# A change to a kernel

A Trainium2 kernel in Tile for eight cores. Each change is traced through the code before it is run; then its result is given, and at the end why.

## The inputs

From the reference program:

~~~python
kernel_name = 'mk_adj_preln_d2_adj_r2_bf4812'
~~~

The reference program's inputs, by name, type and shape, before any split over the cores:

~~~text
x: bfloat16 [8192, 128]
adj: bfloat16 [8192, 8192]
L0_gnn_h: bfloat16 [8192, 128]
L1_gnn_W_msg: bfloat16 [128, 128]
L1_gnn_b_msg: bfloat16 [128]
L1_gnn_W_ih: bfloat16 [384, 128]
L1_gnn_W_hh: bfloat16 [384, 128]
L1_gnn_b_ih: bfloat16 [384]
L1_gnn_b_hh: bfloat16 [384]
~~~

## The kernel

This version passes the check below.

~~~python
from concourse import mybir
import concourse.bass as bass
BF = mybir.dt.bfloat16
F32 = mybir.dt.float32
ACT = mybir.ActivationFunctionType
ALU = mybir.AluOpType
ENG = mybir.EngineType
CORES = ("core_a", "core_b", "hbm")
def input_shard_spec():
    return {"adj": (CORES, None), "x": (CORES, None), "L0_gnn_h": (CORES, None)}
def kernel(tc, ins, outs):
    nc = tc.nc
    adj, x, h = ins["adj"], ins["x"], ins["L0_gnn_h"]
    out = outs[0]
    def rows(ap):
        return ap.rearrange("(p t) f -> p (t f)", t=8)
    adj_v = adj.rearrange("(m b e) (R q k) -> b R e q m k", m=128, b=4, e=2, R=8, q=4)
    out_v = out.rearrange("(R p t) f -> p R (t f)", R=8, p=128, t=8)
    with (
        tc.sbuf_pool(name="big", bufs=1) as big,
        tc.sbuf_pool(name="land", bufs=7) as land,
        tc.sbuf_pool(name="const", bufs=1) as cp,
        tc.sbuf_pool(name="work", bufs=2) as wp,
        tc.sbuf_pool(name="gates", bufs=1) as gp,
        tc.psum_pool(name="psl1", bufs=1) as psl1,
        tc.psum_pool(name="psl0", bufs=2) as psl0,
        tc.psum_pool(name="psg", bufs=1) as psg,
        tc.psum_pool(name="pst", bufs=2) as pst,
    ):
        T = [big.tile([128, 32, 256], F32, name=f"T{b}") for b in range(4)]
        H0 = [big.tile([128, 8, 256], BF, name=f"H0_{k}") for k in range(4)]
        M1 = [big.tile([128, 8, 128], BF, name=f"M1_{t}") for t in range(8)]
        PIECES = [(0, slice(0, 128)), (1, slice(0, 128)), (2, slice(0, 128)), (3, slice(0, 64)), (3, slice(64, 128))]
        Y = [H0[b] for b in range(4)]
        xo = cp.tile([128, 8, 128], BF, name="xo")
        x_rows = rows(x)
        for k in range(2):
            nc.sync.dma_start(
                out=xo[:, 4 * k : 4 * k + 4, :].rearrange("p t f -> p (t f)"), in_=x_rows[:, 512 * k : 512 * k + 512]
            )
        ho = cp.tile([128, 8, 128], BF, name="ho")
        h0 = cp.tile([128, 8, 128], BF, name="h0")
        eps = cp.tile([128, 1], F32, name="eps")
        warm = cp.tile([128, 1], F32, name="warm")
        def stats(src, n, tag):
            st = wp.tile([128, n, 6], F32, name=f"st{tag}")
            mv = wp.tile([128, n, 2], F32, name=f"mv{tag}")
            for t in range(n):
                nc.vector.bn_stats(out=st[:, t, :], in_=src[:, t, :])
            for t in range(n):
                nc.vector.bn_aggr(out=mv[:, t, :], in_=st[:, t, :])
            return mv
        with (
            tc.collective(
                replica_groups=[list(range(8))], shared_outs=[t[:] for t in H0 + M1], sems=17
            ) as cc,
            tc.manual_schedule(engines={ENG.PE, ENG.DVE, ENG.Activation, ENG.Pool}),
        ):
            def gather(k, dst, src):
                n = cc.remote_dma_broadcast_einops(dst, src, remote_sem=cc.sems[k], repeat="R p c -> S p R c")
                cc.wait_inc(cc.sems[k], n, acquire=[dst])
            def load(k):
                t, R = divmod(k, 8)
                b, e = divmod(t, 2)
                A = land.tile([128, 4, 256], BF, name="A")
                nc.sync.dma_start(out=A[:], in_=adj_v[b, R, e])
                nc.vector.transpose(
                    out=T[b][:, 4 * R : 4 * R + 4, 128 * e : 128 * e + 128].rearrange("p c (r s) -> p s c r", s=4),
                    in_=A[:].rearrange("p s k -> p (s k)").bitcast(F32).rearrange("p (s r c) -> p s c r", s=4, c=4),
                )
            nc.vector.memset(eps[:], 1e-5)
            nc.vector.memset(warm[:], 1.0)
            nc.scalar.activation(warm[:], warm[:], ACT.Sqrt)
            def ln0_stats(k):
                mv = stats(xo[:, 2 * k : 2 * k + 2, :], 2, f"a{k}")
                sd = wp.tile([128, 2], F32, name=f"sd{k}")
                nc.scalar.activation(sd[:], mv[:, :, 1], ACT.Sqrt, bias=eps[:])
                return mv, sd
            def ln0_apply(k, mv, sd):
                rs = wp.tile([128, 2], F32, name=f"rs{k}")
                nc.vector.reciprocal(out=rs[:], in_=sd[:])
                hk = h0[:, 2 * k : 2 * k + 2, :]
                if k % 2 == 0:
                    for t in range(2):
                        nc.vector.tensor_scalar(
                            out=hk[:, t, :], in0=xo[:, 2 * k + t, :], scalar1=mv[:, t, 0:1], scalar2=rs[:, t : t + 1],
                            op0=ALU.subtract, op1=ALU.mult,
                        )
                    nc.vector.tensor_scalar_max(out=hk, in0=hk, scalar1=0.0)
                else:
                    nn = wp.tile([128, 2], F32, name=f"nn{k}")
                    nc.vector.scalar_tensor_tensor(
                        out=nn[:], in0=mv[:, :, 0], scalar=-1.0, in1=rs[:], op0=ALU.mult, op1=ALU.mult
                    )
                    for t in range(2):
                        nc.scalar.activation(
                            hk[:, t, :], xo[:, 2 * k + t, :], ACT.Relu, bias=nn[:, t : t + 1], scale=rs[:, t : t + 1]
                        )
                gather(k, H0[k][:], hk.rearrange("p t f -> p (t f)"))
            s0, s1 = ln0_stats(0), ln0_stats(1)
            ln0_apply(0, *s0)
            s2 = ln0_stats(2)
            ln0_apply(1, *s1)
            s3 = ln0_stats(3)
            ln0_apply(2, *s2)
            ln0_apply(3, *s3)
            nc.scalar.activation(warm[:], warm[:], ACT.Sigmoid)
            wn = cp.tile([128, 8, 128], BF, name="wn")
            wt = cp.tile([128, 8, 128], BF, name="wt")
            bias = cp.tile([128, 4], F32, name="bias")
            idf = cp.tile([128, 128], F32, name="idf")
            idb = cp.tile([128, 128], BF, name="idb")
            nc.gpsimd.memset(idf[:], 0.0)
            nc.gpsimd.affine_select(
                out=idf[:], in_=idf[:], compare_op=ALU.not_equal, fill=1.0, base=0,
                pattern=[[-1, 128]], channel_multiplier=1,
            )
            nc.gpsimd.memset(wn[:, 7, :], 0.0)
            def side_loads(k):
                if k == 5:
                    nc.sync.dma_start(out=wn[:, 0, :], in_=ins["L1_gnn_W_msg"][:, :])
                if k in (8, 32):
                    lo = 512 * (k // 32)
                    nc.sync.dma_start(
                        out=ho[:].rearrange("p t f -> p (t f)")[:, lo : lo + 512], in_=rows(h)[:, lo : lo + 512]
                    )
                if k == 46:
                    nc.sync.dma_start(out=wn[:, 1:4, :], in_=ins["L1_gnn_W_ih"].rearrange("(t p) f -> p t f", p=128))
                    nc.sync.dma_start(out=wn[:, 4:7, :], in_=ins["L1_gnn_W_hh"].rearrange("(t p) f -> p t f", p=128))
                    nc.sync.dma_start(out=wn[0:3, 7, :], in_=ins["L1_gnn_b_ih"].rearrange("(o p) -> o p", o=3))
                    nc.sync.dma_start(out=wn[3:6, 7, :], in_=ins["L1_gnn_b_hh"].rearrange("(o p) -> o p", o=3))
                    nc.sync.dma_start(out=wn[6:7, 7, :], in_=ins["L1_gnn_b_msg"].rearrange("(o p) -> o p", o=1))
            wmT = wt[:, 0, :]
            wihT = [wt[:, 1 + i, :] for i in range(3)]
            whhT = [wt[:, 4 + i, :] for i in range(3)]
            bcol = cp.tile([128, 7], F32, name="bcol")
            b_r, b_z = bias[:, 0:1], bias[:, 1:2]
            b_in, b_hn, b_msg = bcol[:, 2:3], bcol[:, 5:6], bcol[:, 6:7]
            def weight_transposes(ts):
                for t in ts:
                    tp = pst.tile([128, 512], F32, name="tp")
                    tpb = tp[:].bitcast(BF)[:, 0:128]
                    nc.tensor.transpose(tpb, wn[:, t, :], idb[:])
                    if t < 7:
                        nc.scalar.copy(out=wt[:, t, :], in_=tpb)
                    else:
                        nc.scalar.copy(out=bcol[:], in_=tpb[:, 0:7])
                if 7 in ts:
                    nc.gpsimd.tensor_add(out=bias[:, 0:2], in0=bcol[:, 0:2], in1=bcol[:, 3:5])
            base = cp.tile([128, 8, 128], F32, name="base")
            x1 = base
            h1 = cp.tile([128, 8, 128], BF, name="h1")
            h1T = cp.tile([128, 8, 128], BF, name="h1T")
            acc1t = [psl1.tile([128, 512], F32, name=f"acc1_{b}") for b in range(2)]
            acc1 = [acc1t[b % 2][:, (b // 2) * 256 : (b // 2) * 256 + 256] for b in range(4)]
            def adjT(b, R, c, e):
                return T[b][:, 4 * R + c, :].bitcast(BF).rearrange("p (i e)->p i e", e=2)[:, :, e]
            def l0_mm(t, R, acc, js):
                b, e = divmod(t, 2)
                for j in js:
                    nc.tensor.matmul(
                        acc[:, 0:128], lhsT=adjT(b, R, j // 2, j % 2)[:, e * 128 : e * 128 + 128],
                        rhs=H0[j // 2][:, R, (j % 2) * 128 : (j % 2) * 128 + 128],
                        start=(R == 0 and j == 0), stop=(R == 7 and j == 7), skip_group_check=True,
                    )
            mhalf = cp.tile([128, 1], F32, name="mhalf")
            nc.gpsimd.memset(mhalf[:], -0.5)
            def post(t, acc):
                xt = x1[:, t, :]
                nc.vector.scalar_tensor_tensor(
                    out=xt, in0=acc[:, 0:128], scalar=0.9, in1=xt, op0=ALU.mult, op1=ALU.add
                )
                mv = stats(x1[:, t : t + 1, :], 1, "b")
                ve = wp.tile([128, 1], F32, name="ve")
                nc.vector.tensor_scalar_add(out=ve[:], in0=mv[:, 0, 1:2], scalar1=1e-5)
                rp = wp.tile([128, 1], F32, name="rp")
                nc.gpsimd.tensor_tensor(out=rp[:], in0=ve[:], in1=mhalf[:], op=ALU.pow)
                nm = wp.tile([128, 1], F32, name="nm")
                nc.vector.tensor_scalar_mul(out=nm[:], in0=mv[:, 0, 0:1], scalar1=-1.0)
                nn = wp.tile([128, 1], F32, name="nn")
                nc.gpsimd.tensor_mul(out=nn[:], in0=nm[:], in1=rp[:])
                nc.scalar.activation(h1[:, t, :], xt, ACT.Relu, bias=nn[:], scale=rp[:])
            def m_tr(t):
                tp = pst.tile([128, 512], F32, name="tp")
                tpb = tp[:].bitcast(BF)[:, 0:128]
                nc.tensor.transpose(tpb, h1[:, t, :], idb[:])
                nc.scalar.copy(out=h1T[:, t, :], in_=tpb)
            def m_mm(t):
                mp = pst.tile([128, 512], F32, name="tp")
                nc.tensor.matmul(mp[:, 0:128], lhsT=h1T[:, t, :], rhs=wmT, start=True, stop=True)
                m = wp.tile([128, 128], BF, name="m")
                nc.scalar.copy(out=m[:], in_=mp[:, 0:128])
                gather(4 + t, M1[t][:], m[:])
            opened = set()
            def l1_mm(t, b, half, ps=slice(0, 128), last=False):
                c, e = divmod(t, 2)
                o = acc1[b].rearrange("f (e p) -> f e p", e=2)[:, :, ps]
                for R in range(4 * half, 4 * half + 4):
                    nc.tensor.matmul(
                        o, lhsT=M1[t][:, R, :], rhs=adjT(b, R, c, e).rearrange("k (e p) -> k e p", e=2)[:, :, ps],
                        start=(b % 2 not in opened), stop=(last and R == 4 * half + 3), skip_group_check=True,
                    )
                    opened.add(b % 2)
            def gru_pre(i):
                b, ps = PIECES[i]
                n = ps.stop - ps.start
                pool, names = (psg, ("ga", "gb")) if i % 2 == 0 else (psl0, ("acc0", "acc0"))
                ga, gb = [pool.tile([128, 512], F32, name=nm) for nm in names]
                hT = h1T[:, 2 * b : 2 * b + 2, ps]
                g = [
                    gt[:, o : o + 2 * n].rearrange("f (e p) -> f e p", e=2)
                    for gt, o in ((ga, 0), (ga, 2 * n), (gb, 0), (gb, 2 * n))
                ]
                nc.tensor.matmul(g[0], lhsT=whhT[0], rhs=hT, start=True, stop=False, skip_group_check=True)
                nc.tensor.matmul(g[1], lhsT=whhT[1], rhs=hT, start=False, stop=False, skip_group_check=True)
                nc.tensor.matmul(g[3], lhsT=whhT[2], rhs=hT, start=True, stop=True, skip_group_check=True)
                return g, hT
            def l1_msg(i):
                b, ps = PIECES[i]
                msg = wp.tile([128, 2, ps.stop - ps.start], BF, name=f"msg{ps.start}_{ps.stop}")
                nc.scalar.activation(
                    msg[:], acc1[b].rearrange("f (e p) -> f e p", e=2)[:, :, ps], ACT.Relu, bias=b_msg
                )
                return msg
            def l1_gates(i, g, hT, msg):
                b, ps = PIECES[i]
                for k in (0, 2, 1):
                    nc.tensor.matmul(g[k], lhsT=wihT[k], rhs=msg[:], start=False, stop=True, skip_group_check=True)
                r, z, zc, n2, nn = [
                    gp.tile([128, 2, 128], F32, name=nm)[:, :, ps] for nm in ("gr", "gz", "gzc", "gn2", "gnn")
                ]
                zh, p1 = zhp[i % 2]
                nc.scalar.activation(r, g[0], ACT.Sigmoid, bias=b_r)
                nc.vector.scalar_tensor_tensor(out=n2, in0=g[3], scalar=b_hn, in1=r, op0=ALU.add, op1=ALU.mult)
                nc.scalar.activation(z, g[1], ACT.Sigmoid, bias=b_z)
                nc.vector.tensor_add(out=n2, in0=n2, in1=g[2])
                nc.scalar.activation(nn, n2, ACT.Tanh, bias=b_in)
                nc.vector.tensor_scalar(out=zc, in0=z, scalar1=-1.0, scalar2=1.0, op0=ALU.mult, op1=ALU.add)
                nc.vector.tensor_mul(out=zh[:, :, ps], in0=z, in1=hT)
                nc.vector.tensor_mul(out=p1[:, :, ps], in0=nn, in1=zc)
                return zh, p1
            def l1_out(i, zh, p1):
                b, ps = PIECES[i]
                tp = pst.tile([128, 512], F32, name="tp")
                for k, s in enumerate((zh, p1)):
                    for e in range(2):
                        nc.tensor.matmul(
                            tp[:, e * 128 : e * 128 + 128], lhsT=s[:, e, :], rhs=idb[:],
                            start=(k == 0 and e == 0), stop=(k == 1), skip_group_check=True,
                        )
                yb = wp.tile([128, 2, 128], BF, name="yb")
                nc.vector.tensor_add(
                    out=yb[ps], in0=tp[ps, 0:256].rearrange("p (t f) -> p t f", t=2), in1=x1[ps, 2 * b : 2 * b + 2, :]
                )
                gather(12 + i, Y[b][ps], yb[ps].rearrange("p t f -> p (t f)"))
                nc.sync.dma_start(out=out_v[ps, :, 256 * b : 256 * b + 256], in_=Y[b][ps])
            zhp = [[cp.tile([128, 2, 128], BF, name=f"{nm}{k}") for nm in ("zh", "p1")] for k in range(2)]
            for pair in zhp:
                for z in pair:
                    nc.gpsimd.memset(z[:], 0.0)
            ahead = list(range(64))
            def load_to(k):
                while ahead and ahead[0] <= k:
                    side_loads(ahead[0])
                    load(ahead.pop(0))
            LEAD = [2, 2, 3, 3, 4, 4, 4, 4]
            UNIT = 0.53
            units = [(t, b, half) for b in range(4) for t in range(8) for half in range(2)]
            now, ready = 12.0, {}
            def arrive(k):
                return 23.2 + 0.8 * (k - 5) + (k >= 8) * 0.4 + (k >= 32) * 0.4 + (k >= 46) * 1.2 + 0.73 * max(0, k // 8 - 1)
            def fill_unit():
                for u in units:
                    t, b, half = u
                    if t < 7 and ready.get(t, 1e9) <= now and arrive(16 * b + 8 + 4 * half + 3) <= now:
                        units.remove(u)
                        l1_mm(*u)
                        return True
                return False
            load_to(2)
            nc.vector.tensor_copy(out=idb[:], in_=idf[:])
            load_to(4)
            accs, pending = {}, []
            def run_pending():
                nonlocal now
                for p in list(pending):
                    if p[0] <= now:
                        pending.remove(p)
                        p[1](*p[2:])
                        now += 0.07
            HEAD = 6
            for t in range(8):
                acc = psl0.tile([128, 512], F32, name="acc0")
                if t == 0:
                    load_to(HEAD)
                    for q in range(4):
                        for R in range(HEAD):
                            l0_mm(0, R, acc, (2 * q, 2 * q + 1))
                            now += 0.14
                    weight_transposes([0])
                    now = max(now, arrive(HEAD))
                for R in range(8):
                    if t == 0 and R < HEAD:
                        continue
                    k = 8 * t + R
                    load_to(k + LEAD[t])
                    while now < arrive(k):
                        run_pending()
                        if fill_unit():
                            now += UNIT
                        else:
                            now += 0.1
                    run_pending()
                    if k == 54:
                        weight_transposes(range(1, 8))
                    l0_mm(t, R, acc, range(8))
                    now += UNIT
                    if R == 6:
                        nc.vector.scalar_tensor_tensor(
                            out=base[:, t, :], in0=ho[:, t, :], scalar=0.1, in1=xo[:, t, :], op0=ALU.mult, op1=ALU.add
                        )
                post(t, acc)
                done = max(now, arrive(min(63, 8 * t + 7 + LEAD[t])) - 0.4)
                pending.append((done + 2.6, m_tr, t))
                pending.append((done + 3.2, m_mm, t))
                ready[t] = done + 8.5
            while now < ready[7]:
                run_pending()
                if fill_unit():
                    now += UNIT
                else:
                    now += 0.1
            print("left", len(units), now, ready)
            for p in pending:
                p[1](*p[2:])
            rest = [u for u in units if u[0] < 7]
            blocks = [[u for u in rest if u[1] == b] for b in range(3)]
            blocks += [[u + (PIECES[i][1],) for u in rest if u[1] == 3] for i in (3, 4)]
            now = 0.0
            msgs, pre, st, t_msg, t_gate, t_free = {}, {}, {}, {}, {}, [0.0, 0.0]
            n_last = n_gate = n_out = 0
            while n_out < 5:
                if n_out < n_gate and t_gate[n_out] <= now:
                    l1_out(n_out, *st[n_out])
                    n_out += 1
                    now += 0.3
                elif n_gate < n_last and n_gate - n_out < 2 and t_msg[n_gate] <= now and t_free[n_gate % 2] <= now:
                    i = n_gate
                    st[i] = l1_gates(i, *gru_pre(i), msgs[i])
                    now += 0.8 if i < 3 else 0.4
                    t_gate[i] = now + (3.2 if i < 3 else 2.4)
                    t_free[i % 2] = t_gate[i] - 0.6
                    n_gate += 1
                elif n_last < 5 and not blocks[n_last] and n_last - n_gate < 2:
                    i = n_last
                    b, ps = PIECES[i]
                    for half in range(2):
                        l1_mm(7, b, half, ps, half == 1)
                    now += 1.06 if i < 3 else 0.54
                    msgs[i] = l1_msg(i)
                    t_msg[i] = now + 0.6
                    n_last += 1
                else:
                    todo = [q for q in blocks if q]
                    if todo:
                        u = todo[0].pop(0)
                        l1_mm(*u)
                        now += 0.53 if len(u) == 3 else 0.27
                    else:
                        now += 0.1
~~~

## The check

Each version is built for the chip and then run in the instruction-level simulator with its race detector on. The run must end, and the outputs must be finite and agree with the reference within bounds. A version can fail by a data race, a semaphore race, a deadlock, NaN or inf, wrong values, a read of memory that it has not written, or a refusal by the build. The simulator fills memory that was never written with NaN and refuses most reads of bytes that still belong to an earlier tile. Tile gives a tile its slot at its first write; tiles of one tag take their slots in the order in which the code first writes them, while other ready work may be reordered; a deadlock over slots is found when the kernel is built.

## Change 1, to the kernel above

~~~diff
--- before.py
+++ after.py
@@ -54,7 +54,7 @@
             tc.collective(
                 replica_groups=[list(range(8))], shared_outs=[t[:] for t in H0 + M1], sems=17
             ) as cc,
-            tc.manual_schedule(engines={ENG.PE, ENG.DVE, ENG.Activation, ENG.Pool}),
+            tc.manual_schedule(engines={ENG.PE, ENG.DVE, ENG.Activation, ENG.Pool, ENG.SP}),
         ):
             def gather(k, dst, src):
                 n = cc.remote_dma_broadcast_einops(dst, src, remote_sem=cc.sems[k], repeat="R p c -> S p R c")
@@ -263,12 +263,13 @@
                 while ahead and ahead[0] <= k:
                     side_loads(ahead[0])
                     load(ahead.pop(0))
-            LEAD = [2, 2, 3, 3, 4, 4, 4, 4]
+            LEAD = [1, 2, 2, 3, 3, 3, 3, 3]
             UNIT = 0.53
             units = [(t, b, half) for b in range(4) for t in range(8) for half in range(2)]
             now, ready = 12.0, {}
             def arrive(k):
-                return 23.2 + 0.8 * (k - 5) + (k >= 8) * 0.4 + (k >= 32) * 0.4 + (k >= 46) * 1.2 + 0.73 * max(0, k // 8 - 1)
+                late = 0.4 * (k >= 8) + 0.4 * (k >= 32) + 1.2 * (k >= 46) + 0.73 * max(0, k // 8 - 1)
+                return 25.1 + 0.794 * (k - 7) + late
             def fill_unit():
                 for u in units:
                     t, b, half = u
@@ -315,15 +316,15 @@
                         weight_transposes(range(1, 8))
                     l0_mm(t, R, acc, range(8))
                     now += UNIT
-                    if R == 6:
+                    if R == 5 + 2 * (t == 0):
                         nc.vector.scalar_tensor_tensor(
                             out=base[:, t, :], in0=ho[:, t, :], scalar=0.1, in1=xo[:, t, :], op0=ALU.mult, op1=ALU.add
                         )
                 post(t, acc)
-                done = max(now, arrive(min(63, 8 * t + 7 + LEAD[t])) - 0.4)
-                pending.append((done + 2.6, m_tr, t))
-                pending.append((done + 3.2, m_mm, t))
-                ready[t] = done + 8.5
+                start = max(now + 0.15, arrive(min(63, 8 * t + 7 + LEAD[t])) - 0.17)
+                pending.append((start + 2.4, m_tr, t))
+                pending.append((start + 3.0, m_mm, t))
+                ready[t] = start + 8.2
             while now < ready[7]:
                 run_pending()
                 if fill_unit():
~~~

### Trace

**Step 1. The hunks in order.**
- Hunk 1 adds `ENG.SP` to `manual_schedule`, so the queue behind `nc.sync.dma_start` keeps code order. It touches the `A` loads (tag `A`, 7 slots), the `wn` and `ho` side loads and the `out_v` stores. The `xo` loads are written before the block.
- Hunk 2 lowers `LEAD` to `[1, 2, 2, 3, 3, 3, 3, 3]`. This moves the emission points of `load(k)`, of its `nc.vector.transpose` and of the side loads.
- Hunk 2 also rewrites `arrive(k)`, which gates `fill_unit` (reads of `T[b]` and `M1[t]`, writes of the `acc1` banks).
- Hunk 3 moves the write of `base[:, t, :]` to R = 7 for t = 0 and R = 5 otherwise. It reads `ho` and `xo`.
- Hunk 3 also renames `done` to `start` with new offsets, which touches `pending` and `ready`.

**Step 2. SP in code order: can a load wait on something behind it?**
The land pool has 7 slots. `load(7)` takes the slot of `load(0)`, whose only reader is the transpose written directly after that load. `load(63)` waits likewise for transpose 56. DVE is also in code order, so the question becomes whether a transpose sits behind a DVE instruction that needs a later load.

The blocking DVE instruction is the first one in `post(t, acc)`, which needs all of `l0_mm(t, 0..7)`. For t = 0 those need transposes 0 to 7. At k = 7 `load_to(8)` has already written transposes up to 8, ahead of `post(0)` on DVE. For t = 3, k = 31, `load_to(34)` comes first. For t = 7, `load_to(66)` has emptied `ahead` at 63. Every needed transpose is earlier in code, so no cycle closes through `A`.

**Step 3. Other waits on SP.**
`side_loads(46)` writes `wn[0:3, 7, :]` after `nc.gpsimd.memset(wn[:, 7, :], 0.0)`. That memset is written before any load, and the Pool instructions ahead of it have only earlier dependencies.

The output store `out_v[ps, :, ...]` reads `Y[b][ps]` after `gather(12 + i, ...)`. It blocks SP until all cores have sent piece i. By then all 64 loads have been issued, and only later stores stand behind it. `l1_out(i)` on every core depends on PE, DVE, ACT and Pool work, none of which needs an SP store.

Which engine issues `cc.remote_dma_broadcast_einops` or carries `wait_inc` is not printed. If it is SP, `gather(4 + t)` would sit in SP order after loads up to about 8t+7+LEAD. It waits for `m`, which comes from `post(t)`, whose loads are all earlier. The peers run the same order, so the wait on their data also points backwards. The ready signals of the collective are not printed either, so nothing is claimed about them.

**Step 4. Could another pool tag now wait forwards?**
`acc0` has 2 slots. `acc` for t = 2 needs `post(0)`, which is written earlier. `gru_pre(1)` takes both slots after `post(7)`, and `gru_pre(3)` takes them after `l1_gates(1)` has been written whole. `tp` is allocated, filled and read inside one helper each time. `msg0_128` has 2 slots: piece 2 is written only under `n_last - n_gate < 2`, so gate 0 has been written by then. No forward wait appears.

**Step 5. LEAD: does any matmul read `T` before its transpose is written?**
For t = 0, `load_to(HEAD)` covers 0 to 6 and the head loop uses R = 0 to 5. Then k = 6 calls `load_to(7)` and k = 7 calls `load_to(8)`. At t = 1, k = 8 calls `load_to(10)`. The lead is at least 1 throughout, so `l0_mm(t, R)` always has its own k.

The side loads also hold. Load 5 brings `wn[:, 0, :]` before `weight_transposes([0])`. At k = 54 `load_to(57)` is past 46, so `wn[:, 1:8]` has its writers before `weight_transposes(range(1, 8))`.

**Step 6. `fill_unit` with a smaller lead: could a unit be emitted before its loads?**
A unit reads `adjT(b, R, c, e)` with `e` the half of the packed word, across all 256 rows of block b. It therefore needs loads up to 16b + 8 + 4·half + 3. The test is `arrive(...) <= now`.

In the loop, `fill_unit` follows `run_pending()`, which can add 0.07 per entry to `now` after `while now < arrive(k)` was tested. Two entries give 0.14. One step of `arrive` is at least 0.794, so `now` stays below `arrive(k + 1)`. The largest index allowed is k, already loaded by `load_to(k + LEAD[t])`. `arrive` increases everywhere because each term of `late` is nondecreasing: `arrive(7)` = 25.1, `arrive(8)` = 25.894 + 0.4 = 26.294.

In `while now < ready[7]` all 64 loads are written. The suspicion closes there.

**Step 7. `M1[t]` before its gather?**
For t = 0, `now` is about 25.6 after R = 7. `arrive(8) - 0.17` = 26.124, so `start` = 26.12, with `m_tr` at 28.52, `m_mm` at 29.12 and `ready[0]` at 34.32. `run_pending()` precedes each `fill_unit()`, and the gap between `m_mm` and `ready` is 5.2, while one advance of `now` in the loop is about 0.6. So `gather(4 + t, M1[t][:], m[:])` is always written first, and real arrival is held by `wait_inc(..., acquire=[dst])`. `m_tr` precedes `m_mm` both in list order and in time. For t = 7 both fall due before `ready[7]`, and anything left is flushed by `for p in pending`.

**Step 8. The moved `base` write.**
For t = 0, R = 7 is not skipped by `R < HEAD`. `load_to(8)` runs just before, and `side_loads(8)` writes columns 0 to 511 of `ho`, which are tiles 0 to 3. Had it stayed at R = 6, `load_to(7)` would have left `ho` unwritten, and `2 * (t == 0)` prevents that. For t = 3, R = 5 still needs only the first half. For t = 4, k = 37 calls `load_to(40)`, past 32, so columns 512 to 1023 have their writer. `post(t)` follows in each case, so `x1` (the same tile) is written before its in-place update.

**Step 9. `acc1` flags under a different fill order.**
`start=(b % 2 not in opened)` marks only the first matmul in each bank. The Trainium skill's PSUM page states that this clears the bits of the whole bank in the written quadrants and that a later group's first write then overwrites. The columns of `acc1[0]` and `acc1[2]` are disjoint, so any order gives the same sums. Units not filled go to `rest`, and t = 7 is always last.

**Step 10. Names, and `Y` over `H0`.**
`done` has no remaining use, and `start` as a local does not touch the keyword `start=`. `Y[b]` is overwritten remotely only after `M1[7]` has come from every core, and each core sends that after its last `l0_mm`.

**Step 11. Weighing.**
No fault follows from the printed lines. The riskiest new access is the `ho` read for t = 0 under the lead of 1, closed by `if R == 5 + 2 * (t == 0)` with `load_to(k + LEAD[t])` reaching 8. The remaining doubt is the collective's unseen instructions on an SP now held in order, which would show as a deadlock. The forecast is a pass.

Verdict before the run: it passes the check (chance of passing: 88 in 100).

### Result

The version passed the check.

## Why change 1 passed

A near version read memory that it had not written, or went out of bounds:

~~~text
concourse.bass_interp.WorkerFailure: Worker process crashed during simulation: 1 (exit code 1), 2 (exit code 1), 3 (exit code 1), 5 (exit code 1), 7 (exit code 1), 8 (exit code 1)
Worker 1 raised RuntimeError: Attempt to read data for sbuf tensor ho_140 (id: 23) accessed memory that's uninitialized
(The other workers' errors are in this exception's `raised`, and on stderr.)
~~~

From that version to this one:

~~~diff
--- before.py
+++ after.py
@@ -317,5 +317,5 @@
                     l0_mm(t, R, acc, range(8))
                     now += UNIT
-                    if R == 5 + (t == 0):
+                    if R == 5 + 2 * (t == 0):
                         nc.vector.scalar_tensor_tensor(
                             out=base[:, t, :], in0=ho[:, t, :], scalar=0.1, in1=xo[:, t, :], op0=ALU.mult, op1=ALU.add
~~~

The place most easily broken is the first read of `ho`. Columns 0 to 511 of `ho`, which are tiles 0 to 3, are written by `side_loads(8)`, and that runs only when `load_to` reaches 8.

In the kernel before the change the `base` write stood at `if R == 6`. For t = 0 that is k = 6, and `LEAD[0]` = 2 gave `load_to(8)` just before it. The change lowers `LEAD[0]` to 1, so k = 6 reaches only `load_to(7)`.

The near version wrote `if R == 5 + (t == 0):`, which is R = 6 for t = 0. Its vector instruction therefore read `ho[:, 0, :]` with no earlier writer in the code. The message names this tensor: "sbuf tensor ho_140 ... accessed memory that's uninitialized".

`if R == 5 + 2 * (t == 0):` moves the write to R = 7, where `load_to(7 + 1)` has issued the side load first. For the other tiles R = 5 suffices: t = 1 is at k = 13, and t = 4, the first reader of the second half, is at k = 37 with `load_to(40)`, past 32.

The rule comes from the code and the message: Tile takes an instruction's dependencies from the accesses written before it, so a read written before its writer has nothing to wait for, and the simulator refuses the unwritten bytes to a vector instruction such as this one.

On a chip. No chip run of this version is shown, and a pass in the simulator leaves that open.

The trace in hindsight. The forecast was right, by the right cause. Step 8 decided it: it worked out that R = 6 would leave `load_to(7)` and `ho` unwritten, which is the near version's failure. Two figures are loose. Step 3 puts `gather(4 + t)` after loads up to about 8t+7+LEAD, which is 8 for t = 0; `m_mm(0)` falls due at 29.12, while k = 12 is awaited, so its gather is written after `load_to(14)`. Everything it waits for is still written earlier, so the conclusion of that step stands. Step 7 says `now` is "about 25.6 after R = 7"; it is 24.306 + 0.53 + 0.3 + 0.53 = 25.67, and `start` stays 26.124. Step 3 left open which engine carries `wait_inc`; by default it executes nothing, and accesses of the acquired buffers wait. The engine that issues the broadcasts, and the collective's ready signals, stay unprinted, but the pass shows that SP in code order gave no deadlock in the simulator.

To carry over. When a prefetch lead is shortened, recompute for each side load tied to a load index whether its first reader is still written after that index is reached.
